# A change to a kernel

A Trainium2 kernel in raw Bass. Each change is traced through the code before it is run; then its result is given, and at the end why.

## The inputs

The reference program's inputs, by name, type and shape:

~~~text
L0_attn_u: float32 [8, 1024, 128]
L0_attn_Win: float32 [128, 128]
L0_attn_b_in: float32 [128]
L0_attn_Wg: float32 [128, 128]
L0_attn_bg: float32 [128]
L0_attn_Wout: float32 [128, 128]
L0_attn_bout: float32 [128]
L0_attn_convw: float32 [128, 3]
L0_attn_convb: float32 [128]
L0_attn_A: float32 [128, 16]
L0_attn_Wb: float32 [128, 16]
L0_attn_bb: float32 [16]
L0_attn_Wc: float32 [128, 16]
L0_attn_bc: float32 [16]
L0_attn_Wdt: float32 [128, 128]
L0_attn_bdt: float32 [128]
L0_ffn_Wg: float32 [8, 128]
L0_ffn_W1: float32 [8, 341, 128]
L0_ffn_W2: float32 [8, 341, 128]
L0_ffn_W3: float32 [8, 128, 341]
~~~

## The kernel

This version passes the check below. Parts that the changes do not touch are left out, as marked.

~~~python
from contextlib import ExitStack
import concourse.bass as bass
from concourse import mybir
F32 = mybir.dt.float32
F32R = mybir.dt.float32r
ALU = mybir.AluOpType
ACT = mybir.ActivationFunctionType
AX = mybir.AxisListType
P = 128
EXP_LN = "natural_log_exp_and_others"
HALF = 512
I32 = mybir.dt.int32
U32 = mybir.dt.uint32
LAG = 4
RING = 4
TWO = 32
PAIR = 2
def wait(eng, sem, value):
    if not isinstance(value, int) or value > 0:
        eng.wait_ge(sem, value)
def build(nc, u, Win, b_in, Wg, bg, Wout, bout, convw, convb, A, Wb, bb, Wc, bc, Wdt, bdt,
          Wgate, W1, W2, W3, out):
    B, T, D = u.shape
    N = A.shape[1]
    NT = T // P
    E, H, _ = W1.shape
    HC = -(-H // P)
    HP = HC * P
    assert E == NT and E * H % 2 == 0
    group_of = [0] * (B - 3) + [1] * 2 + [2]
    G = group_of[-1] + 1
    tokens = [group_of.count(g) * T for g in range(G)]
    region = [t + P for t in tokens]
    first_tile = [E * sum(region[0:g]) // P for g in range(G)]
    tiles = E * sum(region) // P
    slots = [-(-((2 * t + E * (P - 1)) // P) // RING) * RING for t in tokens]
    first_slot = [sum(slots[0:g]) for g in range(G)]
    S = sum(slots)
    scatters = [[16 * 2 * NT * sum(group_of[b] == g for b in range(i, B, 2)) for i in range(2)] for g in range(G)]
    assert D == P and T == 2 * HALF and N == 16
    with ExitStack() as ctx:
        def sb(name, shape, dt=F32):
            return ctx.enter_context(nc.sbuf_tensor(name, shape, dt))
        def ps(name, shape, dt=F32):
            return ctx.enter_context(nc.psum_tensor(name, shape, dt))
        def sem(name):
            return ctx.enter_context(nc.semaphore(name))
        ident = sb("ident", [P, P])
        eps_c = sb("eps_c", [P, 1])
        zeros = sb("zeros", [P, P])
        RB = -(-E * H // P)
        raw = sb("raw", [P, 2 * RB + E * HC, D])
        raw1 = raw[:, 0:RB, :]
        raw2 = raw[:, RB:2 * RB, :]
        raw3 = raw[:, 2 * RB:, :].rearrange("p (e c) h -> p e (c h)", e=E)
        x1_row = [sb(f"x1_row{i}", [P, NT, D]) for i in range(2)]
        place = [sb(f"place{i}", [P, 2, NT], U32) for i in range(2)]
        places = sb("places", [P, 2, B * NT])
        gap = sb("gap", [P, B * NT])
        gate1 = sb("gate1", [P, B * NT])
        gate2 = sb("gate2", [P, B * NT])
        base_from = [sb(f"base_from{g}", [P, E]) for g in range(G)]
        base = [sb(f"base{g}", [P, E]) for g in range(G)]
        pad_place = [sb(f"pad_place{g}", [P, E], U32) for g in range(G)]
        slot_expert = sb("slot_expert", [1, S], I32)
        slot_from = sb("slot_from", [1, S], I32)
        skip = [sb(f"skip{g}", [P, E]) for g in range(G)]
        stats = sb("stats", [P, NT, 6])
        mean = sb("mean", [P, NT])
        dif = sb("dif", [P, NT])
        sq = sb("sq", [P, NT])
        var = sb("var", [P, NT])
        lnv = sb("lnv", [P, NT])
        rstd = sb("rstd", [P, NT])
        own = ctx.enter_context(ExitStack())
        def sb(name, shape, dt=F32):
            return own.enter_context(nc.sbuf_tensor(name, shape, dt))
        win = sb("win", [P, D])
        wg = sb("wg", [P, D])
        wdt = sb("wdt", [P, D])
        wbc = sb("wbc", [P, 4 * N])
        a_dn = sb("a_dn", [P, N])
        b_in_c = sb("b_in_c", [P, 1])
        bg_c = sb("bg_c", [P, 1])
        bdt_c = sb("bdt_c", [P, 1])
        cw = sb("cw", [P, 3])
        cb = sb("cb", [P, 1])
        bbc_c = sb("bbc_c", [4 * N, 1])
        pick = sb("pick", [4 * N, 2 * N, P], F32R)
        u_in = sb("u_in", [P, NT, D])
        u_t = sb("u_t", [P, T])
        x_pad = sb("x_pad", [P, T + 2])
        xs = sb("xs", [P, T])
        dt_abs = sb("dt_abs", [P, T])
        dt_relu = sb("dt_relu", [P, T])
        dt = [sb(f"dt{i}", [P, T]) for i in range(2)]
        dtx = [sb(f"dtx{i}", [P, T]) for i in range(2)]
        bc_val = sb("bc_val", [4 * N, T])
        bc_split = [sb(f"bc_split{i}", [4 * N, T], F32R) for i in range(2)]
        decay = sb("decay", [P, RING, T])
        z = [sb(f"z{i}", [P, T]) for i in range(2)]
# ... lines 102 to 114 left out
        before = sb("before", [P, P])
# ... lines 116 to 132 left out
        SM = max(slots)
# ... lines 134 to 143 left out
        def sb(name, shape, dt=F32):
            return ctx.enter_context(nc.sbuf_tensor(name, shape, dt))
        EH = E * H + 2
# ... lines 147 to 162 left out
        x1_rows = nc.dram_tensor("x1_rows", (B * T, D), F32, kind="Internal").ap()
        x_sorted = nc.dram_tensor("x_sorted", (tiles * P, D), F32, kind="Internal").ap()
        y_sorted = nc.dram_tensor("y_sorted", (S * P, D), F32, kind="Internal").ap()
# ... lines 166 to 178 left out
        place_ready, route_step = sem("place_ready"), sem("route_step")
        scattered = [[sem(f"scattered{g}{i}") for i in range(2)] for g in range(G)]
        padded = [sem(f"padded{g}") for g in range(G)]
        table_step, table_ready = sem("table_step"), sem("table_ready")
# ... lines 183 to 221 left out
        IDENT = 2
        CLEARED = 6
        PICKED = CLEARED + 3
        CONSTANTS = PICKED + 9 + 2 * G
        ROUTE = 21
        TABLE = 16
        MIX = 6
        FIRST = 16 * len(first_loads)
        WEIGHTS = 16 * (len(act_loads) + len(sp_loads))
        block = ctx.enter_context(nc.Block())
        HALVES = [slice(h * HALF, (h + 1) * HALF) for h in range(2)]
        def rows(eng, body):
            body(0, 0, first=True, last=False)
            body(1, 1, first=False, last=False)
            with eng.Fori(0, 2) as pair:
                body(pair * 2 + 2, 0, first=False, last=False)
                body(pair * 2 + 3, 1, first=False, last=False)
            body(6, 0, first=False, last=False)
            body(7, 1, first=False, last=True)
        ROUNDS = 2
        assert (S // RING - 2) % ROUNDS == 0
        def all_slots(eng, slot, begin=lambda first, count: None):
            begin(0, RING + 1)
            for s in range(RING + 1):
                slot(s, s % RING, s // RING, s, first=s == 0, last=False)
            with eng.Fori(0, (S // RING - 2) // ROUNDS) as i:
                begin(i * (ROUNDS * RING) + (RING - 1), ROUNDS * RING + 2)
                for k in range(1, ROUNDS * RING + 1):
                    slot(i * (ROUNDS * RING) + (RING + k), k % RING, i * ROUNDS + (1 + k // RING), k + 1, first=False, last=False)
            begin(S - RING - 1, RING + 1)
            for s in range(S - RING + 1, S):
                slot(s, s % RING, s // RING, s - (S - RING - 1), first=False, last=s == S - 1)
# ... lines 254 to 256 left out
        def prep_part(i, part):
            kind, cols, width, dst = preps[i]
            if kind == 3:
                return w3[:, cols // P:(cols + width) // P, part, :]
            return dst[part][:, cols:cols + width]
        def prep_shape(i, t):
            return t.rearrange("p (k m) -> p k m", m=P) if preps[i][0] == 3 else t
        def prep_bank(i):
            return (ps_b, ps_c)[i % 4 // 2][:, HALVES[i % 2]]
        stages = [range(0, 6), range(6, 9), range(9, 12), range(12, len(preps))]
        HE = H + H % 2
# ... lines 268 to 272 left out
        def group(b):
            return group_of[b] if isinstance(b, int) else 0
        @block.sync
        def _(sp):
# ... lines 277 to 303 left out
            def load_slot(s, r):
                if not isinstance(s, int) or s >= RING:
                    wait(sp, xt_in, s - RING + 1)
                tile = sp.value_load(slot_from[0:1, bass.ds(s, 1)], min_val=0, max_val=tiles - 1)
                sp.dma_start(x_slot[:, r, :], x_sorted[bass.ds(tile * P, P)]).then_inc(xs_loaded[r], 16)
            def group_sorted(g):
                sp.wait_ge(table_ready, g + 1)
                sp.wait_ge(padded[g], 16 * E)
                for i in range(2):
                    if scatters[g][i]:
                        sp.wait_ge(scattered[g][i], scatters[g][i])
            group_sorted(0)
            sp.wait_ge(prep_lo, 1)
# ... lines 317 to 331 left out
                sp.wait_ge(mix_ready, b + 1)
                sp.dma_start(out_v[b], x1[:, b * NT:(b + 1) * NT, :]).then_inc(out_stored, 16)
            sp.wait_ge(out_stored, 16 * B)
        @block.gpsimd
        def _(pool):
            stage = prod[0:4 * N, :, :].rearrange("q a (r m) -> q (a r) m", m=P)
            nc.gpsimd.memset(ident[:], 0.0).then_inc(const_ready, 1)
            pool.wait_ge(const_ready, 1)
            nc.gpsimd.affine_select(out=ident[:], in_=ident[:], compare_op=ALU.not_equal, fill=1.0, base=0,
                                    pattern=[[-1, P]], channel_multiplier=1).then_inc(const_ready, 1)
            nc.gpsimd.memset(x_pad[:], 0.0).then_inc(const_ready, 1)
            nc.gpsimd.memset(bout_v, 0.0).then_inc(const_ready, 1)
            nc.gpsimd.memset(ones[:], 1.0).then_inc(const_ready, 1)
            nc.gpsimd.memset(eps_c[:], 1e-5).then_inc(const_ready, 1)
            pool.wait_ge(const_ready, CLEARED)
            nc.gpsimd.memset(stage, 0.0).then_inc(const_ready, 1)
            for part in range(2):
                pool.wait_ge(const_ready, CLEARED + 1 + part)
                nc.gpsimd.affine_select(out=stage, in_=stage, compare_op=ALU.not_equal, fill=1.0,
                                        base=-2 * N * part, pattern=[[-1, 2 * N], [0, P]],
                                        channel_multiplier=1).then_inc(const_ready, 1)
            nc.gpsimd.memset(before[:], 1.0).then_inc(const_ready, 1)
            pool.wait_ge(const_ready, CLEARED + 4)
            nc.gpsimd.affine_select(out=before[:], in_=before[:], compare_op=ALU.is_gt, fill=0.0, base=0,
                                    pattern=[[1, P]], channel_multiplier=-1).then_inc(const_ready, 1)
            nc.gpsimd.memset(zeros[:], 0.0).then_inc(const_ready, 1)
            nc.gpsimd.memset(running[:, 0:1], 0.0).then_inc(const_ready, 1)
            nc.gpsimd.memset(ones_e[:], 1.0).then_inc(const_ready, 1)
            nc.gpsimd.memset(raw3[:, :, H:HP], 0.0).then_inc(const_ready, 1)
            exact = dict(allow_small_or_imprecise_dtypes=True)
            nc.gpsimd.iota(first_high[:], pattern=[[-1, E], [0, NT]], base=E, channel_multiplier=0, **exact).then_inc(const_ready, 1)
            nc.gpsimd.iota(lane[:], pattern=[[0, 1]], base=0, channel_multiplier=1, **exact).then_inc(const_ready, 1)
            nc.gpsimd.iota(slot_no[:], pattern=[[1, SM]], base=0, channel_multiplier=0, **exact).then_inc(const_ready, 1)
            for g in range(G):
                for t in (base_from[g], base[g]):
                    nc.gpsimd.iota(t[:], pattern=[[region[g], E]], base=first_tile[g] * P, channel_multiplier=0,
                                   **exact).then_inc(const_ready, 1)
            def scatter(b, par, j, choices=(0, 1)):
                for k in choices:
                    nc.gpsimd.indirect_dma_start(x_sorted[:, :], bass.IndirectOffsetOnAxis(place[par][:, k, j:j + 1], 0),
                                                 x1_row[par][:, j, :], None).then_inc(scattered[group(b)][par], 16)
            def pad(g, e):
                if e == 0:
                    pool.wait_ge(table_ready, g + 1)
                nc.gpsimd.indirect_dma_start(x_sorted[:, :], bass.IndirectOffsetOnAxis(pad_place[g][:, e:e + 1], 0),
                                             zeros[:], None).then_inc(padded[g], 16)
            def body(b, par, first, last):
                past = not isinstance(b, int) or b >= 2
                for n in range(N):
                    g = b * N + n
                    if past and n == 0:
                        wait(pool, place_ready, b - 1)
                    if n == 2 and (not isinstance(b, int) or b >= 3):
                        wait(pool, scattered[0][1 - par], (b - 1 - (1 - par)) * (8 * 2 * NT))
                    wait(pool, state_ready, g + 1)
                    wait(pool, c_ready, b * (2 * N) + (2 * n + 2))
                    if first and n == 0:
                        pool.wait_ge(pick_ready, 1)
                    if not first or n >= RING:
                        wait(pool, y_added, g - RING + 1)
                    nc.gpsimd.tensor_tensor(prod[:, n % RING, :], state[:, n % RING, :], c_all[:, n % PAIR, :],
                                            ALU.mult).then_inc(prod_ready, 1)
                    if past:
                        scatter(b - 2, par, n // 2, (n % 2,))
            rows(pool, body)
            for e in range(E):
                pad(0, e)
            for b in (B - 2, B - 1):
                pool.wait_ge(place_ready, b + 1)
                for j in range(NT):
                    scatter(b, b % 2, j)
                for e in range(E):
                    pad(group_of[b], e)
            def find_results():
                step = [0]
                def link(ins):
                    step[0] += 1
                    ins.then_inc(result_step, 1)
                    pool.wait_ge(result_step, step[0])
                pool.wait_ge(table_ready, G)
                for g in range(G):
                    first, n = group_of.index(g) * NT, tokens[g] // P
                    mine = places[:, :, first:first + n]
                    last, unused, total = (y_got[0][:, t:t + 2, 0:n] for t in (0, 2, 4))
                    link(nc.gpsimd.memset(total, 0.0))
                    link(nc.gpsimd.tensor_scalar(last, mine, -float(region[g]), None, ALU.add))
                    for e in range(E - 1):
                        link(nc.gpsimd.tensor_scalar(unused, last, base_from[g][:, e:e + 1], skip[g][:, e:e + 1], ALU.is_ge, ALU.mult))
                        link(nc.gpsimd.tensor_tensor(total, total, unused, ALU.add))
                    link(nc.gpsimd.tensor_scalar(total, total, -float(P), None, ALU.mult))
                    link(nc.gpsimd.tensor_tensor(total, total, mine, ALU.add))
                    nc.gpsimd.tensor_scalar(y_place[:, :, first:first + n], total,
                                            float((first_slot[g] - first_tile[g]) * P), None, ALU.add).then_inc(y_place_ready, 1)
                    pool.wait_ge(y_place_ready, g + 1)
            find_results()
            for b in range(B):
                g = group_of[b]
                if b == 0:
                    pool.wait_ge(y_place_ready, G)
                if g < G - 1 and b == group_of.index(g):
                    pool.wait_ge(ys_ready, first_slot[g] + slots[g] + RING)
                if b == group_of.index(G - 1):
                    for r in range(RING):
                        pool.wait_ge(y_saved[r], 16 * S // RING)
                done = y_sorted[0:(first_slot[g] + slots[g]) * P, :]
                for j in range(b * NT, (b + 1) * NT):
                    for k in range(2):
                        nc.gpsimd.indirect_dma_start(y_got[k][:, j, :], None, done,
                                                     bass.IndirectOffsetOnAxis(y_place[:, k, j:j + 1], 0)).then_inc(y_gathered[b], 16)
        @block.tensor
        def _(pe):
            def transpose_u(b):
                wait(pe, u_loaded, (b + 1) * 16)
                for j in range(NT):
                    ins = nc.tensor.transpose(ps_s[:, j * P:(j + 1) * P], u_in[:, j, :], ident[:])
                ins.then_inc(ut_in, 1)
            def project(dst, lhs, rhs, done, part):
                for h in (0, 1) if part is None else (part,):
                    ins = nc.tensor.matmul(dst[:, HALVES[h]], lhs, rhs[:, HALVES[h]], start=True, stop=True)
                if part != 0:
                    ins.then_inc(done, 1)
            def project_x(b, part=None):
                wait(pe, ut_ready, b + 1)
                project(ps_s, win[:], u_t, x_in, part)
            def project_z(b, part=None):
                wait(pe, xpad_ready, b + 1)
                project(ps_s, wg[:], u_t, z_in, part)
            def project_dt(b, part=None):
                wait(pe, xs_ready, b + 1)
                wait(pe, z_ready, b + 1)
                project(ps_s, wdt[:], xs, dt_in, part)
            def project_bc(b, part=None):
                wait(pe, dtabs_ready, b + 1)
                wait(pe, dtrelu_ready, b + 1)
                project(ps_s[0:4 * N], wbc[:], xs, bc_in, part)
            def project_out(b, part=None):
                wait(pe, yz_ready, (b + 1) * 2)
                for h in (0, 1) if part is None else (part,):
                    nc.tensor.matmul(ps_s[:, HALVES[h]], ones_r[:], bout_r[:], start=True, stop=True)
                    for j in range(h * NT // 2, (h + 1) * NT // 2):
                        ins = nc.tensor.matmul(ps_s[:, j * P:(j + 1) * P], yz[:, j * P:(j + 1) * P], wout[:],
                                               start=False, stop=True, skip_group_check=True)
                if part != 0:
                    ins.then_inc(out_in, 1)
            def add_state(b, n):
                wait(pe, prod_ready, b * N + n + 1)
                for h, s in enumerate(HALVES):
                    if n == 0 and (not isinstance(b, int) or b):
                        wait(pe, yz_ready, (b - 1) * 2 + (h + 1))
                    ins = nc.tensor.matmul(ps_y[:, s], ident[:], prod[:, n % RING, s], start=n == 0, stop=n == N - 1)
                ins.then_inc(y_added, 1)
            def broadcast_b(b, par, n):
                if n == 0:
                    wait(pe, bchi_ready, b + 1)
                    wait(pe, bclo_ready, b + 1)
                for h, s in enumerate(HALVES):
                    if not isinstance(b, int) or b * N + n >= 1:
                        wait(pe, drive_ready, b * (2 * N) + (2 * n + h - 1))
                    nc.tensor.matmul(ps_b[:, s], pick[:, n, :], bc_split[par][:, s], start=True, stop=True).then_inc(bB_ready, 1)
            def broadcast_c(b, par, n):
                for h, s in enumerate(HALVES):
                    if not isinstance(b, int) or b * N + n >= 1:
                        wait(pe, c_ready, b * (2 * N) + (2 * n + h - 1))
                    nc.tensor.matmul(ps_c[:, s], pick[:, N + n, :], bc_split[par][:, s], start=True, stop=True).then_inc(bC_ready, 1)
            def transpose_x1(b, par):
                wait(pe, x1_ready, b + 1)
                for j in range(NT):
                    ins = nc.tensor.transpose(ps_s[:, j * P:(j + 1) * P], x1_row[par][:, j, :], ident[:])
                ins.then_inc(x1t_in, 1)
            def route_logits(b):
                wait(pe, x1t_ready, b + 1)
                for j in range(NT):
                    ins = nc.tensor.matmul(ps_s[:, j * E:(j + 1) * E], x1_t[:, j * P:(j + 1) * P], wgate_t[:],
                                           start=True, stop=True)
                ins.then_inc(logit_in, 1)
            def rank_tokens(b):
                wait(pe, count_ready, b + 1)
                nc.tensor.matmul(ps_s[:, 0:E], before[:], count[:], start=True, stop=True)
                nc.tensor.matmul(ps_s[:, E:2 * E], ones[:], count[:], start=True, stop=True).then_inc(rank_in, 1)
# ... lines 511 to 604 left out
            def load_experts(first, count):
                if not isinstance(first, int):
                    pe.wait_ge(table_ready, G)
                expert[:] = nc.values_load_multi_w_load_instructions(
                    slot_expert[0:1, bass.ds(first, count)], [mybir.EngineType.PE], min_val=0, max_val=E - 1,
                    skip_runtime_bounds_check_because="tables() takes an expert below E or the first")[1]
            def three(dst, a_hi, a_lo, b_hi, b_lo, start=True, stop=True):
                nc.tensor.matmul(dst, a_hi, b_hi, start=start, stop=False)
                nc.tensor.matmul(dst, a_hi, b_lo, start=False, stop=False)
                return nc.tensor.matmul(dst, a_lo, b_hi, start=False, stop=stop)
            def turn_x(s, r, turn):
                wait(pe, xs_loaded[r], (turn + 1) * 16)
                nc.tensor.transpose(ps_xt, x_slot[:, r, :], ident[:]).then_inc(xt_in, 1)
            def hidden_one(s, p, e):
                wait(pe, xlo_ready, s + 1)
                wait(pe, silu_ready, s)
                cut = bass.ds(e * H, H + H % 2)
                three(ps_h1, x_hi[:, p, :], x_lo[:, p, :], w1[0][:, cut], w1[1][:, cut]).then_inc(h1_in, 1)
            def hidden_two(s, p, e):
                cut = bass.ds(e * H, H + H % 2)
                three(ps_h2, x_hi[:, p, :], x_lo[:, p, :], w2[0][:, cut], w2[1][:, cut]).then_inc(h2_in, 1)
            def turn_hidden(s, p):
                wait(pe, hid_ready, s + 1)
                for c in range(HC):
                    ins = nc.tensor.transpose(ps_ht[p][:, c * P:(c + 1) * P], hid[:, p, c * P:(c + 1) * P], ident[:])
                ins.then_inc(ht_in, 1)
            def out_rows(s, p, e):
                wait(pe, htlo_ready, s + 1)
                wait(pe, ys_ready, s)
                chunk = lambda c, both: w3.rearrange("p k i m -> p (k i m)")[:, bass.ds(e * (2 * HP) + 2 * P * c, P * (1 + both))]
                for c in range(HC):
                    nc.tensor.matmul(ps_yo, hid_hi[:, p, c * P:(c + 1) * P], chunk(c, True), start=c == 0, stop=c == HC - 1)
                for c in range(HC):
                    ins = nc.tensor.matmul(ps_yo[:, 0:D], hid_lo[:, p, c * P:(c + 1) * P], chunk(c, False), start=False,
                                           stop=c == HC - 1, skip_group_check=True)
                ins.then_inc(yo_in, 1)
# ... lines 641 to 643 left out
            def slot(s, r, turn, at, first, last):
                hidden_one(s, r % 2, expert[at])
                if not first:
                    turn_hidden(s - 1, (r - 1) % 2)
                if not last:
                    turn_x(s + 1, (r + 1) % RING, turn + (r + 1) // RING)
                hidden_two(s, r % 2, expert[at])
                if not isinstance(s, int) or s >= 2:
                    out_rows(s - 2, r % 2, expert[at - 2])
# ... lines 653 to 657 left out
        def _(act):
            def evacuate_u(b):
                wait(act, ut_in, b + 1)
                wait(act, z_in, b)
                nc.scalar.copy(u_t[:], ps_s[:]).then_inc(ut_ready, 1)
            def evacuate_x(b):
                wait(act, x_in, b + 1)
                wait(act, conv_ready, b)
                nc.scalar.activation(x_pad[:, 1:T + 1], ps_s[:], ACT.Identity, bias=b_in_c[:]).then_inc(xpad_ready, 1)
            def silu_z(b, par):
                wait(act, z_in, b + 1)
                wait(act, yz_ready, (b - 1) * 2)
                nc.scalar.activation(z[par][:], ps_s[:], ACT.Silu, bias=bg_c[:]).then_inc(z_ready, 1)
            def silu_x(b):
                wait(act, conv_ready, b + 1)
                nc.scalar.activation(xs[:], xs[:], ACT.Silu).then_inc(xs_ready, 1)
                act.preload_act_table_set(EXP_LN)
            def abs_dt(b):
                wait(act, dt_in, b + 1)
                wait(act, dt_ready, b)
                nc.scalar.activation(dt_abs[:], ps_s[:], ACT.Abs, bias=bdt_c[:]).then_inc(dtabs_ready, 1)
            def relu_dt(b):
                wait(act, dt_ready, b)
                nc.scalar.activation(dt_relu[:], ps_s[:], ACT.Relu, bias=bdt_c[:]).then_inc(dtrelu_ready, 1)
            def exp_dt(b):
                wait(act, dtabs_ready, b + 1)
                nc.scalar.activation(dt_abs[:], dt_abs[:], ACT.Exp, scale=-1.0).then_inc(dtexp_ready, 1)
            def ln_dt(b):
                wait(act, dtexp_ready, b + 1)
                nc.scalar.activation(dt_abs[:], dt_abs[:], ACT.Ln, bias=1.0).then_inc(dtln_ready, 1)
            def evacuate_bc(b):
                wait(act, bc_in, b + 1)
                wait(act, bclo_ready, b)
                nc.scalar.activation(bc_val[:], ps_s[0:4 * N, :], ACT.Identity, bias=bbc_c[:]).then_inc(bcval_ready, 1)
            def round_bc(b, par):
                wait(act, bcval_ready, b + 1)
                wait(act, bC_ready, (b - 1) * (2 * N))
                nc.scalar.copy(bc_split[par][:], bc_val[:]).then_inc(bchi_ready, 1)
            def decay_of(b, par, n):
                g = b * N + n
                if n == 0:
                    wait(act, dt_ready, b + 1)
                if not isinstance(g, int) or g >= RING:
                    wait(act, state_ready, g - RING + 1)
                nc.scalar.activation(decay[:, n % RING, :], dt[par][:], ACT.Exp, scale=a_dn[:, n:n + 1]).then_inc(decay_ready, 1)
            def row_ln(b):
                wait(act, agg_part, 3 * b + 3)
                nc.scalar.activation(lnv[:], var[:], ACT.Ln, bias=eps_c[:], scale=1.0 / P).then_inc(lnv_ready, 1)
            def row_rstd(b):
                wait(act, lnv_ready, b + 1)
                nc.scalar.activation(rstd[:], lnv[:], ACT.Exp, scale=-0.5).then_inc(rstd_ready, 1)
            def evacuate_x1(b):
                wait(act, x1t_in, b + 1)
                wait(act, logit_in, b)
                nc.scalar.copy(x1_t[:], ps_s[:]).then_inc(x1t_ready, 1)
# ... lines 713 to 758 left out
                            silu_x(b + 1)
                        if n == 8:
                            abs_dt(b + 1)
                            relu_dt(b + 1)
                        if n == 9:
                            evacuate_bc(b + 1)
                            exp_dt(b + 1)
                            ln_dt(b + 1)
                        if n == 10:
                            round_bc(b + 1, 1 - par)
            rows(act, body)
            def round_weights(pieces):
                for i in pieces:
                    act.wait_ge(prep_in, i + 1)
                    width = preps[i][2]
                    nc.scalar.copy(prep_part(i, 0), prep_shape(i, prep_bank(i)[:, 0:width])).then_inc(prep_hi, 1)
            act.wait_ge(state_ready, B * N)
            round_weights(stages[0])
            round_weights(stages[1])
            row_ln(B - 1)
            row_rstd(B - 1)
            round_weights(stages[2])
            evacuate_x1(B - 1)
            round_weights(stages[3])
            def round_x(s, p):
                wait(act, xt_in, s + 1)
                nc.scalar.copy(x_hi[:, p, :], ps_xt).then_inc(xhi_ready, 1)
            def silu_hidden(s, p):
                wait(act, h1_in, s + 1)
                nc.scalar.activation(act1[:, p, :], ps_h1[:, 0:H], ACT.Silu).then_inc(silu_ready, 1)
            def round_hidden(s, p):
                wait(act, ht_in, s + 1)
                nc.scalar.copy(hid_hi[:, p, :], ps_ht[p]).then_inc(hthi_ready, 1)
            def save_slot(s, r):
                wait(act, ys_ready, s + 1)
                act.dma_start(y_sorted[bass.ds(s * P, P)], y_slot[:, r, :]).then_inc(y_saved[r], 16)
            act.preload_act_table(ACT.Silu)
            round_x(0, 0)
            def slot(s, r, turn, at, first, last):
                silu_hidden(s, r % 2)
                if not last:
                    round_x(s + 1, (r + 1) % 2)
                if not first:
                    round_hidden(s - 1, (r - 1) % 2)
                if not isinstance(s, int) or s >= 3:
                    save_slot(s - 3, (r - 3) % RING)
            all_slots(act, slot)
            round_hidden(S - 1, (S - 1) % 2)
            for s in (S - 3, S - 2, S - 1):
                save_slot(s, s % RING)
            act.preload_act_table_set(EXP_LN)
            nc.scalar.activation(gate2[:], gap[:], ACT.Exp).then_inc(gate_step, 1)
            def scale_first(b):
                if b == 0:
                    act.wait_ge(gate_step, 3)
                act.wait_ge(y_gathered[b], 16 * 2 * NT)
                for j in range(b * NT, (b + 1) * NT):
                    ins = nc.scalar.activation(y_got[0][:, j, :], y_got[0][:, j, :], ACT.Copy, scale=gate1[:, j:j + 1])
                ins.then_inc(mix_scaled, 1)
            def mix_deviation(b):
                p = b % 2
                act.wait_ge(mix_step, MIX * (b + 1))
                nc.scalar.activation(mix_lnv[:, p, :], mix_var[:, p, :], ACT.Ln, bias=eps_c[:], scale=1.0 / P).then_inc(mix_ln, 1)
                act.wait_ge(mix_ln, b + 1)
                nc.scalar.activation(mix_rs[:, p, :], mix_lnv[:, p, :], ACT.Exp, scale=-0.5).then_inc(mix_rstd, 1)
            def mix_normalise(b):
                act.wait_ge(mix_off_ready, b + 1)
                for j in range(NT):
                    ins = nc.scalar.activation(x1[:, b * NT + j, :], x1[:, b * NT + j, :], ACT.Identity,
                                               bias=mix_off[:, b % 2, j:j + 1], scale=mix_rs[:, b % 2, j:j + 1])
                ins.then_inc(mix_ready, 1)
            for b in range(B):
                scale_first(b)
                if b:
                    mix_normalise(b - 1)
                mix_deviation(b)
            mix_normalise(B - 1)
        @block.vector
        def _(dve):
            def conv(b, part=None):
                if part != 1:
                    conv_two(b)
                if part != 0:
                    conv_last(b)
            def conv_two(b):
                wait(dve, xpad_ready, b + 1)
                wait(dve, dtx_ready, b)
                wait(dve, bc_in, b)
                nc.vector.tensor_scalar(xs[:], x_pad[:, 0:T], cw[:, 0:1], cb[:], ALU.mult, ALU.add).then_inc(conv_part, 1)
                wait(dve, conv_part, 2 * b + 1)
                nc.vector.scalar_tensor_tensor(out=xs[:], in0=x_pad[:, 1:T + 1], scalar=cw[:, 1:2], in1=xs[:],
                                               op0=ALU.mult, op1=ALU.add).then_inc(conv_part, 1)
            def conv_last(b):
                wait(dve, conv_part, 2 * b + 2)
                nc.vector.scalar_tensor_tensor(out=xs[:], in0=x_pad[:, 2:T + 2], scalar=cw[:, 2:3], in1=xs[:],
                                               op0=ALU.mult, op1=ALU.add).then_inc(conv_ready, 1)
            def sum_dt(b, par):
                wait(dve, dtln_ready, b + 1)
                wait(dve, dtrelu_ready, b + 1)
                wait(dve, dtx_ready, b - 1)
                wait(dve, decay_ready, (b - 1) * N)
                nc.vector.tensor_tensor(dt[par][:], dt_relu[:], dt_abs[:], ALU.add).then_inc(dt_ready, 1)
            def mul_dtx(b, par):
                wait(dve, dt_ready, b + 1)
                wait(dve, drive_ready, (b - 1) * (2 * N))
                nc.vector.tensor_tensor(dtx[par][:], dt[par][:], xs[:], ALU.mult).then_inc(dtx_ready, 1)
            def low_bc(b, par):
                wait(dve, bchi_ready, b + 1)
                lo = slice(2 * N, 4 * N)
                nc.vector.tensor_tensor(bc_split[par][lo, :], bc_val[lo, :], bc_split[par][lo, :].bitcast(F32),
                                        ALU.subtract).then_inc(bclo_ready, 1)
            def drive_of(b, par, n):
                g = b * N + n
                if n == 0:
                    wait(dve, dtx_ready, b + 1)
                if not isinstance(g, int) or g >= RING:
                    wait(dve, prod_ready, g - RING + 1)
                for h, s in enumerate(HALVES):
                    wait(dve, bB_ready, b * (2 * N) + (2 * n + h + 1))
                    nc.vector.tensor_tensor(state[:, n % RING, s], dtx[par][:, s], ps_b[:, s], ALU.mult).then_inc(drive_ready, 1)
            def scan(b, n):
                g = b * N + n
                wait(dve, drive_ready, b * (2 * N) + (2 * n + 2))
                wait(dve, decay_ready, g + 1)
                nc.vector.tensor_tensor_scan(state[:, n % RING, :], decay[:, n % RING, :], state[:, n % RING, :], 0.0,
                                             ALU.mult, ALU.add).then_inc(state_ready, 1)
            def gate_y(b, par):
                wait(dve, y_added, (b + 1) * N)
                wait(dve, z_ready, b + 1)
                wait(dve, logit_in, b)
                for s in HALVES:
                    nc.vector.tensor_tensor(yz[:, s], ps_y[:, s], z[par][:, s], ALU.mult).then_inc(yz_ready, 1)
            def residual(b, par):
                wait(dve, out_in, b + 1)
                wait(dve, ures_loaded, (b + 1) * 16)
                nc.vector.tensor_tensor(res[:].rearrange("p n d -> p (n d)"), ps_s[:],
                                        u_res[:].rearrange("p n d -> p (n d)"), ALU.add).then_inc(res_ready, 1)
            def statistics(b):
                wait(dve, res_ready, b + 1)
                for j in range(NT):
                    ins = nc.vector.bn_stats(stats[:, j, :], res[:, j, :])
                ins.then_inc(stats_ready, 1)
            def aggregate(b):
                wait(dve, stats_ready, b + 1)
                nc.vector.tensor_tensor(mean[:], stats[:, :, 1], stats[:, :, 4], ALU.add)
                nc.vector.tensor_tensor(dif[:], stats[:, :, 1], stats[:, :, 4], ALU.subtract)
                nc.vector.tensor_tensor(sq[:], stats[:, :, 2], stats[:, :, 5], ALU.add).then_inc(agg_part, 1)
                wait(dve, agg_part, 3 * b + 1)
                nc.vector.tensor_scalar(mean[:], mean[:], 0.5, None, ALU.mult)
                nc.vector.tensor_tensor(dif[:], dif[:], dif[:], ALU.mult).then_inc(agg_part, 1)
                wait(dve, agg_part, 3 * b + 2)
                nc.vector.scalar_tensor_tensor(out=var[:], in0=dif[:], scalar=P / 4.0, in1=sq[:],
                                               op0=ALU.mult, op1=ALU.add).then_inc(agg_part, 1)
            def normalise(b, par, part=None):
                wait(dve, rstd_ready, b + 1)
                if isinstance(b, int) and b == B - 1:
                    dve.wait_ge(scattered[group_of[b - 2]][par], scatters[group_of[b - 2]][par])
                else:
                    wait(dve, prod_ready, (b + 1) * N + 3)
                for j in range(NT) if part is None else range(part * NT // 2, (part + 1) * NT // 2):
                    ins = nc.vector.tensor_scalar(x1_row[par][:, j, :], res[:, j, :], mean[:, j:j + 1], rstd[:, j:j + 1],
                                                  ALU.subtract, ALU.mult)
                if part != 0:
                    ins.then_inc(x1_ready, 1)
            by_tile = lambda t: t[:].rearrange("p e j -> p j e")
            each_expert = lambda t: t[:].unsqueeze(1).broadcast_to([P, E, NT])
            each_tile = lambda t: t[:].unsqueeze(2).broadcast_to([P, E, NT])
            flat = lambda t: t[:].rearrange("p e j -> p (e j)")
            def choose(b, part=None):
                k = [6 if part == 1 else 0]
                def link(ins):
                    k[0] += 1
                    ins.then_inc(route_step, 1)
                    wait(dve, route_step, b * ROUTE + k[0])
                def pick_top(values, top, dst):
                    link(nc.vector.tensor_reduce(dst[:], by_tile(values), AX.X, ALU.max))
                    link(nc.vector.tensor_tensor(top[:], values[:], each_expert(dst), ALU.is_equal))
                    link(nc.vector.tensor_tensor(top[:], top[:], first_high[:], ALU.mult))
                    link(nc.vector.tensor_reduce(index[:], by_tile(top), AX.X, ALU.max))
                    link(nc.vector.tensor_tensor(top[:], first_high[:], each_expert(index), ALU.is_equal))
                if part != 1:
                    wait(dve, logit_in, b + 1)
                    ins = nc.vector.tensor_copy(logit[:], ps_s[:, 0:E * NT].rearrange("p (j e) -> p e j", e=E))
                    ins.then_inc(logit_ready, 1)
                    wait(dve, logit_ready, b + 1)
                    pick_top(logit, top1, best)
                    link(nc.vector.scalar_tensor_tensor(out=flat(logit2), in0=flat(top1), scalar=-3.0e38, in1=flat(logit),
                                                        op0=ALU.mult, op1=ALU.add))
                if part == 0:
                    return
                pick_top(logit2, top2, best2)
                nc.vector.tensor_tensor(gap[:, bass.ds(b * NT, NT)], best2[:], best[:], ALU.subtract)
                link(nc.vector.tensor_tensor(chosen[:], top1[:], top2[:], ALU.add))
                link(nc.vector.tensor_tensor_scan(running[:, 1:], ones[:, 0:E * NT], flat(chosen), 0.0, ALU.mult, ALU.add))
                nc.vector.tensor_tensor(count[:], running[:, NT::NT], running[:, 0:E * NT:NT], ALU.subtract).then_inc(count_ready, 1)
                assert k[0] == ROUTE - 8
            def locate(b, par):
                g = group(b)
                k = [ROUTE - 8]
                def link(ins):
                    k[0] += 1
                    ins.then_inc(route_step, 1)
                    wait(dve, route_step, b * ROUTE + k[0])
                wait(dve, count_ready, b + 1)
                link(nc.vector.tensor_tensor(offset[:], base[g][:], running[:, 0:E * NT:NT], ALU.subtract))
                wait(dve, rank_in, b + 1)
                link(nc.vector.tensor_tensor(offset[:], offset[:], ps_s[:, 0:E], ALU.add))
                nc.vector.tensor_tensor(base[g][:], base[g][:], ps_s[:, E:2 * E], ALU.add).then_inc(rank_drained, 1)
                link(nc.vector.tensor_tensor(flat(rank), running[:, 1:], flat(chosen), ALU.subtract))
                link(nc.vector.tensor_tensor(rank[:], rank[:], each_tile(offset), ALU.add))
                for i, top in enumerate((top1, top2)):
                    link(nc.vector.tensor_tensor(part[:], top[:], rank[:], ALU.mult))
                    link(nc.vector.tensor_reduce(place_f[:, i, :], by_tile(part), AX.X, ALU.add))
                nc.vector.tensor_copy(place[par][:], place_f[:])
                nc.vector.tensor_copy(places[:, :, bass.ds(b * NT, NT)], place_f[:]).then_inc(place_ready, 1)
                assert k[0] == ROUTE
            def tables(g, part=None):
                n, o, k = slots[g], first_slot[g], [g * TABLE + (0, 7, 11)[part or 0]]
                def link(ins):
                    k[0] += 1
                    ins.then_inc(table_step, 1)
                    dve.wait_ge(table_step, k[0])
                number, one = slot_no[:, 0:n], slice(0, 1)
                by_slot = lambda t: t[one, :].unsqueeze(1).broadcast_to([1, n, E])
                if part in (None, 0):
                    dve.wait_ge(rank_drained, sum(k <= g for k in group_of))
                    link(nc.vector.tensor_tensor(pad_place[g][:], base[g][:], lane[:].broadcast_to([P, E]), ALU.add))
                    link(nc.vector.tensor_tensor(n_tiles[:], base[g][:], base_from[g][:], ALU.subtract))
                    link(nc.vector.tensor_scalar(n_tiles_i[:], n_tiles[:], float(P - 1), None, ALU.add))
                    link(nc.vector.tensor_scalar(n_tiles_i[:], n_tiles_i[:], 7, None, ALU.logical_shift_right))
                    link(nc.vector.tensor_copy(n_tiles[:], n_tiles_i[:]))
                    link(nc.vector.tensor_tensor_scan(done_at[:], ones_e[:], n_tiles[:], 0.0, ALU.mult, ALU.add))
                    link(nc.vector.tensor_scalar(skip[g][:], n_tiles[:], -1.0, float(region[g] // P), ALU.mult, ALU.add))
                if part in (None, 1):
                    link(nc.vector.tensor_tensor(passed[:, 0:n, :], number.unsqueeze(2).broadcast_to([1, n, E]), by_slot(done_at), ALU.is_ge))
                    link(nc.vector.tensor_reduce(t_expert[:, 0:n], passed[:, 0:n, :], AX.X, ALU.add))
                    link(nc.vector.tensor_tensor(passed[:, 0:n, :], passed[:, 0:n, :], by_slot(skip[g]), ALU.mult))
                    link(nc.vector.tensor_reduce(t_tile[:, 0:n], passed[:, 0:n, :], AX.X, ALU.add))
                if part in (None, 2):
                    link(nc.vector.tensor_scalar(t_used[:, 0:n], number, done_at[one, E - 1:E], None, ALU.is_lt))
                    link(nc.vector.tensor_tensor(slot_expert[:, o:o + n], t_expert[:, 0:n], t_used[:, 0:n], ALU.mult))
                    link(nc.vector.scalar_tensor_tensor(out=t_tile[:, 0:n], in0=t_tile[:, 0:n], scalar=float(first_tile[g]), in1=number,
                                                        op0=ALU.add, op1=ALU.add))
                    link(nc.vector.scalar_tensor_tensor(out=t_tile[:, 0:n], in0=t_tile[:, 0:n], scalar=-float(first_tile[g]),
                                                        in1=t_used[:, 0:n], op0=ALU.add, op1=ALU.mult))
                    link(nc.vector.tensor_scalar(slot_from[:, o:o + n], t_tile[:, 0:n], float(first_tile[g]), None, ALU.add))
                    assert k[0] == (g + 1) * TABLE
                    nc.vector.tensor_copy(t_tile[:, 0:1], number[:, 0:1]).then_inc(table_ready, 1)
            dve.wait_ge(first_loaded, FIRST)
            conv(0)
            dve.wait_ge(const_ready, PICKED)
            nc.vector.tensor_copy(pick[:], prod[0:4 * N, :, :].rearrange("q a (r m) -> q (a r) m", m=P)).then_inc(pick_ready, 1)
            dve.wait_ge(w_loaded, WEIGHTS)
            dve.wait_ge(const_ready, CONSTANTS)
            dve.wait_ge(bout_hi, 1)
            nc.vector.tensor_tensor(bout_r[TWO:, :], bout_v[TWO:, :], bout_r[TWO:, :].bitcast(F32), ALU.subtract)
            low_bc(0, 0)
            sum_dt(0, 0)
            mul_dtx(0, 0)
            def body(b, par, first, last):
                for n in range(N):
                    drive_of(b, par, n)
                    if n == LAG and not first:
                        gate_y(b - 1, 1 - par)
                    if n:
                        scan(b, n - 1)
                    elif not first:
                        scan(b - 1, N - 1)
                    if not first:
                        if n == 6:
                            residual(b - 1, 1 - par)
                        if n == 7:
                            statistics(b - 1)
                            aggregate(b - 1)
                        if n == 9:
                            normalise(b - 1, 1 - par)
                        if n == 12:
                            choose(b - 1, 0)
                        if n == 13:
                            choose(b - 1, 1)
                        if n == 15:
                            locate(b - 1, 1 - par)
                    if last and n == 1:
                        tables(0)
                    if not last:
                        if n in (3, 4):
                            conv(b + 1, n - 3)
                        if n == 10:
                            sum_dt(b + 1, 1 - par)
                        if n == 11:
                            low_bc(b + 1, 1 - par)
                        if n == 14:
                            mul_dtx(b + 1, 1 - par)
            rows(dve, body)
            def low_weights(pieces):
                for i in pieces:
                    dve.wait_ge(prep_hi, i + 1)
                    width = preps[i][2]
                    nc.vector.tensor_tensor(prep_part(i, 1), prep_shape(i, prep_bank(i)[:, 0:width]), prep_part(i, 0).bitcast(F32),
                                            ALU.subtract).then_inc(prep_lo, 1)
            scan(B - 1, N - 1)
            low_weights(stages[0])
            gate_y(B - 1, 1)
            tables(1)
            low_weights(stages[1])
            residual(B - 1, 1)
            statistics(B - 1)
            aggregate(B - 1)
            low_weights(stages[2])
            normalise(B - 1, 1)
            for w in w1 + w2:
                nc.vector.memset(w[:, E * H:].bitcast(F32), 0.0)
            nc.vector.memset(hid[:, :, H:HP], 0.0)
            low_weights(stages[3])
            choose(B - 1)
            locate(B - 1, 1)
            def low_x(s, p):
                wait(dve, xhi_ready, s + 1)
                nc.vector.tensor_tensor(x_lo[:, p, :], ps_xt, x_hi[:, p, :].bitcast(F32), ALU.subtract).then_inc(xlo_ready, 1)
            def multiply(s, p):
                wait(dve, silu_ready, s + 1)
                wait(dve, h2_in, s + 1)
                nc.vector.tensor_tensor(hid[:, p, 0:H], act1[:, p, :], ps_h2[:, 0:H], ALU.mult).then_inc(hid_ready, 1)
            def low_hidden(s, p):
                wait(dve, hthi_ready, s + 1)
                nc.vector.tensor_tensor(hid_lo[:, p, :], ps_ht[p], hid_hi[:, p, :].bitcast(F32), ALU.subtract).then_inc(htlo_ready, 1)
            def evacuate_y(s, r, turn):
                wait(dve, yo_in, s + 1)
                wait(dve, y_saved[r], turn * 16)
                nc.vector.tensor_reduce(y_slot[:, r, :], ps_yo.rearrange("p (i d) -> p d i", i=2), AX.X, ALU.add).then_inc(ys_ready, 1)
            low_x(0, 0)
            def slot(s, r, turn, at, first, last):
                if not last:
                    low_x(s + 1, (r + 1) % 2)
                multiply(s, r % 2)
                if isinstance(s, int) and s < 3:
                    tables(G - 1, s)
                if not first:
                    low_hidden(s - 1, (r - 1) % 2)
                if not isinstance(s, int) or s >= 2:
                    evacuate_y(s - 2, (r - 2) % RING, turn - (1 if r < 2 else 0))
            all_slots(dve, slot)
            low_hidden(S - 1, (S - 1) % 2)
            for s in (S - 2, S - 1):
                evacuate_y(s, s % RING, s // RING)
            dve.wait_ge(x1_loaded, 16)
            dve.wait_ge(gate_step, 1)
            nc.vector.tensor_scalar(gate1[:], gate2[:], 1.0, None, ALU.add).then_inc(gate_step, 1)
            dve.wait_ge(gate_step, 2)
            nc.vector.reciprocal(gate1[:], gate1[:]).then_inc(gate_step, 1)
            dve.wait_ge(gate_step, 3)
            nc.vector.tensor_tensor(gate2[:], gate2[:], gate1[:], ALU.mult).then_inc(gate_step, 1)
            dve.wait_ge(gate_step, 4)
            def weigh(b):
                wait(dve, y_gathered[b], 16 * 2 * NT)
                for j in range(b * NT, (b + 1) * NT):
                    ins = nc.vector.scalar_tensor_tensor(out=x1[:, j, :], in0=y_got[1][:, j, :], scalar=gate2[:, j:j + 1],
                                                         in1=x1[:, j, :], op0=ALU.mult, op1=ALU.add)
                ins.then_inc(mix_step, 1)
            def mix(b):
                at, rows_ = MIX * b, slice(b * NT, (b + 1) * NT)
                dve.wait_ge(mix_step, at + 1)
                dve.wait_ge(mix_scaled, b + 1)
                nc.vector.tensor_tensor(x1[:, rows_, :], x1[:, rows_, :], y_got[0][:, rows_, :], ALU.add).then_inc(mix_step, 1)
                dve.wait_ge(mix_step, at + 2)
                for j in range(NT):
                    ins = nc.vector.bn_stats(stats[:, j, :], x1[:, b * NT + j, :])
                ins.then_inc(mix_step, 1)
            def mix_statistics(b):
                at, p = MIX * b + 3, b % 2
                dve.wait_ge(mix_step, at)
                wait(dve, mix_ln, b - 1)
                nc.vector.tensor_tensor(mix_mean[:, p, :], stats[:, :, 1], stats[:, :, 4], ALU.add)
                nc.vector.tensor_tensor(dif[:], stats[:, :, 1], stats[:, :, 4], ALU.subtract)
                nc.vector.tensor_tensor(sq[:], stats[:, :, 2], stats[:, :, 5], ALU.add).then_inc(mix_step, 1)
                dve.wait_ge(mix_step, at + 1)
                nc.vector.tensor_tensor(dif[:], dif[:], dif[:], ALU.mult).then_inc(mix_step, 1)
                dve.wait_ge(mix_step, at + 2)
                nc.vector.scalar_tensor_tensor(out=mix_var[:, p, :], in0=dif[:], scalar=P / 4.0, in1=sq[:],
                                               op0=ALU.mult, op1=ALU.add).then_inc(mix_step, 1)
            def mix_offset(b):
                wait(dve, mix_rstd, b + 1)
                wait(dve, mix_ready, b - 1)
                nc.vector.scalar_tensor_tensor(out=mix_off[:, b % 2, :], in0=mix_mean[:, b % 2, :], scalar=-0.5,
                                               in1=mix_rs[:, b % 2, :], op0=ALU.mult, op1=ALU.mult).then_inc(mix_off_ready, 1)
# ... lines 1144 to 1150 left out
_INS = ['L0_attn_u', 'L0_attn_Win', 'L0_attn_b_in', 'L0_attn_Wg', 'L0_attn_bg', 'L0_attn_Wout', 'L0_attn_bout',
        'L0_attn_convw', 'L0_attn_convb', 'L0_attn_A', 'L0_attn_Wb', 'L0_attn_bb', 'L0_attn_Wc', 'L0_attn_bc',
        'L0_attn_Wdt', 'L0_attn_bdt', 'L0_ffn_Wg', 'L0_ffn_W1', 'L0_ffn_W2', 'L0_ffn_W3']
def kernel(**inputs):
# ... lines 1155 to 1160 left out
    for name in _INS:
        a = _np.ascontiguousarray(inputs[name])
        arrays[f"in_{name}_dram"] = a
        args.append(nc.dram_tensor(f"in_{name}_dram", a.shape, _mybir.dt.from_np(a.dtype), kind="ExternalInput").ap())
    args.append(nc.dram_tensor("out_0_dram", (8, 1024, 128), _mybir.dt.float32, kind="ExternalOutput").ap())
# ... lines 1166 to 1169 left out
~~~

## The check

Each version is built for the chip and then run in the instruction-level simulator with its race detector on. The run must end, and the outputs must be finite and agree with the reference within bounds. A version can fail by a data race, a semaphore race, a deadlock, NaN or inf, wrong values, a read of memory that it has not written, or a refusal by the build. The simulator fills memory that was never written with NaN and refuses most reads of bytes that still belong to an earlier tile.

## Change 1, to the kernel above

~~~diff
--- before.py
+++ after.py
@@ -27,7 +27,7 @@
     HC = -(-H // P)
     HP = HC * P
     assert E == NT and E * H % 2 == 0
-    group_of = [0] * (B - 3) + [1] * 2 + [2]
+    group_of = [0] * (B - 3) + [1] * 3
     G = group_of[-1] + 1
     tokens = [group_of.count(g) * T for g in range(G)]
     region = [t + P for t in tokens]
@@ -400,8 +400,8 @@
                 pool.wait_ge(place_ready, b + 1)
                 for j in range(NT):
                     scatter(b, b % 2, j)
-                for e in range(E):
-                    pad(group_of[b], e)
+            for e in range(E):
+                pad(G - 1, e)
             def find_results():
                 step = [0]
                 def link(ins):
@@ -827,8 +827,10 @@
                     ins = nc.scalar.activation(x1[:, b * NT + j, :], x1[:, b * NT + j, :], ACT.Identity,
                                                bias=mix_off[:, b % 2, j:j + 1], scale=mix_rs[:, b % 2, j:j + 1])
                 ins.then_inc(mix_ready, 1)
+            scale_first(0)
             for b in range(B):
-                scale_first(b)
+                if b + 1 < B:
+                    scale_first(b + 1)
                 if b:
                     mix_normalise(b - 1)
                 mix_deviation(b)
@@ -912,7 +914,8 @@
             def normalise(b, par, part=None):
                 wait(dve, rstd_ready, b + 1)
                 if isinstance(b, int) and b == B - 1:
-                    dve.wait_ge(scattered[group_of[b - 2]][par], scatters[group_of[b - 2]][par])
+                    g = group_of[b - 2]
+                    dve.wait_ge(scattered[g][par], 16 * 2 * NT * sum(group_of[k] == g for k in range(par, b, 2)))
                 else:
                     wait(dve, prod_ready, (b + 1) * N + 3)
                 for j in range(NT) if part is None else range(part * NT // 2, (part + 1) * NT // 2):
@@ -1059,7 +1062,6 @@
             scan(B - 1, N - 1)
             low_weights(stages[0])
             gate_y(B - 1, 1)
-            tables(1)
             low_weights(stages[1])
             residual(B - 1, 1)
             statistics(B - 1)
~~~

### Trace

1. The diff, hunk by hunk.
- `group_of` becomes `[0]*5 + [1]*3`. This alters G, `tokens`, `region`, `first_tile`, `slots`, `S` and `scatters`, and the count of `base`, `pad_place`, `skip`, `scattered` and `padded`.
- gpsimd: the pads of the last group are issued once, after both tail scatters.
- scalar: `scale_first` runs one row ahead, touching `y_got[0]`, `mix_scaled` and `y_gathered`.
- vector `normalise`: a new threshold on `scattered[g][par]` before `x1_row[1]` is rewritten.
- vector: `tables(1)` is removed from the tail.

2. Sizes. B=8, T=1024, NT=E=8.
- `tokens` = [5120, 3072], `region` = [5248, 3200], `first_tile` = [0, 328], `tiles` = 528.
- Slots: (10240+1016)/128 rounds up to 88, a multiple of 4. (6144+1016)/128 = 55.9 gives 56.
- S = 144, was 88+40+24 = 152. The assert computes (36-2)%2 = 0.
- `SM` stays 88, so 56 fits every scratch slice. `x_sorted` has 528 tiles, as many rows as the regions. No printed tensor grows; some `n` slices do.
- `CONSTANTS = PICKED + 9 + 2*G` still matches: `before` twice, `zeros`, `running`, `ones_e`, `raw3` and three iotas make 9, then 2 iotas per group.

3. Are rows in Fori still group 0? `group(b)` returns 0 for a register. Loop bodies have b=2..5. Pool scatters b-2 = 0..3, and vector locates b-1 = 1..4, all group 0. The unrolled body 6 scatters row 4 (group 0) and locates row 5 (group 1). Body 7 scatters row 5 (group 1) and locates row 6 (group 1). All agree with `group_of`. `tables(0)` waits `rank_drained >= 5`, and locate(4) runs in body 5, so that closes.

4. Scatter counts. `scatters` = [[768, 512], [256, 512]]. Pool's n==2 wait uses `scattered[0][1-par]`. In body 6 it is (6-1-1)*128 = 512, rows 1 and 3. In body 7 it is (7-1-0)*128 = 768, rows 0, 2 and 4. Both can be met before their own later scatters. normalise(5) and normalise(6) wait for the prod after it (`(b+1)*N+3`), so rows 3 and 4 have left `x1_row`.

5. Does normalise(7) overwrite `x1_row[1]` under the scatter of row 5? Here b-2 = 5, g = 1, par = 1. The sum over k = 1, 3, 5 counts one, so the wait is `scattered[1][1] >= 256`. Row 5 issues 8*2 DMAs of 16, which is 256. The old expression would now be 512 and include row 7, whose scatter needs `place_ready >= 8`, produced after this wait: a cycle that the new expression avoids. Could row 7's increments help fill the 256? They come only after `place_ready` 8, hence after the wait, so the 256 comes wholly from row 5. The Trainium skill's DMA page warns about partial counts with several DMAs in flight; waiting for the whole sum of those issued avoids it. `place[1]`, written by locate(7), is covered by the same wait.

6. With `tables(1)` removed, who raises `table_ready` to 2? `tables(G - 1, s)` for s = 0, 1, 2 in the vector slot code, now g = 1. Steps: k starts at 16, 23 and 27, and the links are 7, 4 and 5, ending at 32 = (g+1)*TABLE. The last copy increments `table_ready`. Part 0 waits `rank_drained >= 8`, and locate(7) stands earlier on the same queue. Besides the constants `lane`, `ones_e` and `slot_no`, the three parts read only `base[1]`, `base_from[1]` and scratch closed by `link`.

7. Is there a cycle around `table_ready` 2? Vector slots 0..2 need `h2_in` 3 from TensorE. TensorE takes experts 0..4 by `begin(0, 5)`, an int first, without the G wait. Those entries are group 0's, written by `tables(0)`. `x_slot` 0..2 needs `group_sorted(0)`: padded[0] = 128, scattered 768 and 512, `table_ready` 1, none depending on table 2. The later `begin` waits G, after TensorE issued slots 0..4. Pool reaches `pad(1, 0)` and blocks until vector slot 2, having already issued pads 0 and the scatters of rows 6 and 7. This opens. The sync queue's loading loops for later groups are left out. The printed lines show only `group_sorted(g)`, which for g = 1 needs padded 128, 256 and 512, all reachable, provided enough first slots are loaded beforehand as the last group already required.

8. Pads. Pool issues `pad(1, e)` for 8 experts, 128 on `padded[1]`. `pad_place[1]` is base plus lane; an expert holds at most 3072 rows plus 128 pad rows, exactly its region of 3200. Pads touch rows past the last token, so they do not overlap scatters whose completion is not awaited. The zero source `zeros` is unchanged.

9. `find_results`: n = 40 then 24, `mine` is 0:40 then 40:64. `base_from[1]` starts at 328*128 with step 3200, matching `region[1]`. The offset (88-328)*128 is exact in fp32. `y_place_ready` reaches 2 = G. The scratch rows of `y_got[0]` are finished before the first gather through `pool.wait_ge(y_place_ready, G)`.

10. Gathers. b=0: waits `ys_ready >= 0+88+4 = 92`, at most 144. evacuate_y of slots 88..91 waited `y_saved[r] >= 22*16`, so slots 0..87 have landed; reads are limited to rows below 88*128. b=5 is the index of G-1: waits `y_saved[r] >= 576`, and each ring place receives 36 saves of 16 = 576. Rows 5..7 follow. The saves sit before the mixing code on scalar, so they do not depend on it.

11. Scalar order: scale(0), then for b=0: scale(1), deviation(0); b=1: scale(2), normalise(0), deviation(1); b=7: normalise(6), deviation(7), finally normalise(7). scale(0) carries the `gate_step >= 3` wait. Eight increments of `mix_scaled` arrive in row order, so vector's `mix_scaled >= b+1` still means row b. Does scale(b+1) touch what vector reads? mix(b) reads `y_got[0]` rows of b only; the slices are disjoint, and the `y_gathered[b+1]` wait orders the gather. Does scale(5) at b=4 hang? It waits for gathers that depend on saves issued earlier, not on mixing. The relative order of normalise and deviation is unchanged, so `mix_rs` and `mix_lnv` alternate as before, and mix_offset(b) waits `mix_ready >= b-1`, raised by normalise(b-2) in an earlier iteration. No cycle.

12. A remaining suspicion: the late tables scratch now spans 56 slots where the late call spanned 24. Its allocation is in left-out lines; the printed code shows `SM`=88 and gives no sign of a partial overlap. It stays a small risk.

13. Weighing. The riskiest new access is normalise(7)'s write of `x1_row[1]` after a mid-count wait. It closes by the sum 256 and by row 7's scatter depending on `place_ready` 8. The deferred table is produced early enough by `tables(G - 1, s)`. No printed line yields a fault; the residue lies in the unseen loading loops and scratch. The forecast is a pass.

Verdict before the run: it passes the check (chance of passing: 88 in 100).

### Result

The version passed the check.

## Why change 1 passed

A near version deadlocked:

~~~text
DeadlockException: Deadlock detected!
simulate(): machine quiescent with 52 timeline(s) still parked — deadlock:
  core 0 I-1304: parked on SemWait { wait: SyncWait { sync_type: semaphore, id: 117, ant_name: Some("place_ready"), wait_mode: sem_ge_imm, wait_value: Some(8), wait_reg: None }, receive_overhead_ns: 8 }
  core 0 I-141: parked on SemWait { wait: SyncWait { sync_type: semaphore, id: 205, ant_name: Some("x1_ready"), wait_mode: sem_ge_imm, wait_value: Some(8), wait_reg: None }, receive_overhead_ns: 0 }
[cut]
~~~

From that version to this one:

~~~diff
--- before.py
+++ after.py
@@ -915,5 +915,6 @@
                 wait(dve, rstd_ready, b + 1)
                 if isinstance(b, int) and b == B - 1:
-                    dve.wait_ge(scattered[group_of[b - 2]][par], scatters[group_of[b - 2]][par])
+                    g = group_of[b - 2]
+                    dve.wait_ge(scattered[g][par], 16 * 2 * NT * sum(group_of[k] == g for k in range(par, b, 2)))
                 else:
                     wait(dve, prod_ready, (b + 1) * N + 3)
~~~

The change could most easily have broken at `normalise(7)`, which overwrites `x1_row[1]` after row 5's scatters.

With `group_of = [0] * (B - 3) + [1] * 3`, rows 5 and 7 share the semaphore `scattered[1][1]`, whose full total `scatters[1][1]` is 512. Row 5 contributes 8 × 2 × 16 = 256. The version's sum over `range(par, b, 2)` visits rows 1, 3 and 5, counts only row 5, and waits for 256.

The near version waited for 512. Row 7's half comes from scatters behind `pool.wait_ge(place_ready, b + 1)`, that is 8. `place_ready` reaches 8 only in `locate(7)`, after `normalise(7)` on the same vector queue. That is a cycle. Its message shows both ends: a wait for `place_ready` 8 and a wait for `x1_ready` 8, which `normalise(7)` raises. The vector wait itself is not in the printed part, but the differing line names it.

In the earlier passing kernel row 5 was in group 1 and row 7 in group 2, so the full total there was 256.

The rule comes from the code: a wait may count only increments issued without its own progress. 256 is also enough, because it is everything row 5 issues, and row 7 cannot add to it early. The Trainium skill's DMA page ("Why a DMA increments its semaphore by 16 and not by 1") says that only the full count means the data landed.

The trace in hindsight. The forecast was right. Step 5 decided it: it derived 256 against the old 512 and named the cycle through `place_ready` 8 that the near run then showed. Steps 6 and 7 close the removal of `tables(1)`, since `tables(G - 1, s)` now serves group 1.

Step 7 rested on left-out loading loops on the sync queue, and step 12 on left-out scratch allocations; the pass settles both for the simulator only. No run on a chip is shown.

To carry over. When regrouping makes several rows share one semaphore, recompute every wait that uses the group's total, and count only the rows whose DMAs are issued without the waiting instruction, yet all of those it must protect.
